# A change to a kernel

A Trainium2 kernel in raw Bass. Each change is traced through the code before it is run; then its result is given, and at the end why.

## The inputs

From the reference program:

~~~python
kernel_name = 'mk_hybrid_d1_jaxref_r8_3efc69'
~~~

The reference program's inputs, by name, type and shape:

~~~text
L0_attn_a_x: float32 [16, 256, 128]
L0_attn_a_Wq: float32 [128, 128]
L0_attn_a_bq: float32 [128]
L0_attn_a_Wk: float32 [128, 128]
L0_attn_a_bk: float32 [128]
L0_attn_a_Wv: float32 [128, 128]
L0_attn_a_bv: float32 [128]
L0_attn_a_Wo: float32 [128, 128]
L0_attn_a_bo: float32 [128]
L0_attn_a_nrope_freq: float32 [1]
L0_attn_b_attn_w: float32 [384, 128]
L0_attn_b_attn_b: float32 [384]
L0_attn_b_out_w: float32 [128, 128]
L0_attn_b_out_b: float32 [128]
L0_ffn_w1_w: float32 [512, 128]
L0_ffn_w1_s: float32 [512]
L0_ffn_w2_w: float32 [512, 128]
L0_ffn_w2_s: float32 [512]
L0_ffn_h1_w: float32 [512, 512]
L0_ffn_h1_s: float32 [512]
L0_ffn_h2_w: float32 [512, 512]
L0_ffn_h2_s: float32 [512]
L0_ffn_w3_w: float32 [128, 512]
L0_ffn_w3_s: float32 [128]
~~~

## The kernel

This version passes the check below. Parts that the changes do not touch are left out, as marked.

~~~python
from contextlib import ExitStack
import concourse.bass as bass
import numpy as np
from concourse import mybir
F32 = mybir.dt.float32
F32R = mybir.dt.float32r
BF16 = mybir.dt.bfloat16
I32 = mybir.dt.int32
ALU = mybir.AluOpType
ACT = mybir.ActivationFunctionType
AX = mybir.AxisListType
P = 128
# ... lines 13 to 15 left out
TILES = TOK // P
# ... lines 17 to 33 left out
COLS = {}
for _name, _n in (("s1", KC), ("s2", KC), ("h1s", KC), ("h2s", KC), ("b_content", 1), ("b_spatial", 1), ("b_swapped", 1),
                  ("bq_b", 1), ("bk_b", 1), ("freq", 1), ("exponent", 1), ("sign", 1), ("factor", 1), ("w3s", 1)):
    COLS[_name] = (sum(n for _, n in COLS.values()), _n)
N_COLS = sum(n for _, n in COLS.values())
# ... lines 39 to 43 left out
    def after(self, n):
        return Block(self.pair + (self.odd + n) // 2, (self.odd + n) % 2)
# ... lines 46 to 50 left out
def is_block(b, t):
    return isinstance(b.t, int) and b.t == t
def build(nc, io):
    ctx = ExitStack()
    with ctx:
# ... lines 56 to 60 left out
        banks5 = ctx.enter_context(nc.psum_tensor("banks5", [P, 5, 512], F32))
        banks = [banks5[:, i, :] for i in range(5)]
        banks3 = ctx.enter_context(nc.psum_tensor("banks3", [P, 3, 512], F32))
        X = sb("X", [P, B * T // P, E])
        ident = sb("ident", [P, P])
# ... lines 66 to 78 left out
        def col(name, i=0):
            at, _ = COLS[name]
# ... lines 81 to 97 left out
        def pool_constants(pool):
# ... lines 99 to 101 left out
            nc.gpsimd.memset(ident[:, :], 0.0).then_inc(s_const, 1)
            pool.wait_ge(s_const, 4)
            nc.gpsimd.affine_select(out=ident[:, :], in_=ident[:, :], compare_op=ALU.not_equal, fill=1.0,
                                    base=0, pattern=[[-1, P]], channel_multiplier=1).then_inc(s_const, 1)
        CONSTANTS = 5
        class Norm:
# ... lines 108 to 115 left out
            def dve(self, dve, b, first):
                self.dve_stats(dve, b)
                self.dve_apply(dve, b, first)
# ... lines 119 to 125 left out
            def dve_apply(self, dve, b, first):
                t = b.t
                dve.wait_ge(self.rstd, t + 1)
                if not first:
# ... lines 130 to 152 left out
            def pe(self, pe, b, bank):
                pe.wait_ge(self.xn, TILES * (b.t + 1))
                for s in range(TILES):
                    last = nc.tensor.transpose(bank[:, s * P:(s + 1) * P], xn[:, s, :], ident[:, :])
# ... lines 157 to 159 left out
        def mm(out, lhsT, rhs, start=True, stop=True):
            return nc.tensor.matmul(out, lhsT, rhs, start=start, stop=stop)
        def project(bank, w, xT):
            return mm(bank[:, :], w, xT)
        def token_major(bank, xT, w):
            for s in range(TILES):
                last = mm(bank[:, s * P:(s + 1) * P], xT[:, s * P:(s + 1) * P], w)
# ... lines 167 to 169 left out
        def wait(engine, semaphore, value):
            if not isinstance(value, int) or value > 0:
                engine.wait_ge(semaphore, value)
        LAST = BLOCKS - 1
        FIRST_BLOCK, SECOND_BLOCK = Block(0, 0), Block(0, 1)
# ... lines 175 to 195 left out
        def pool_b_constants(pool):
            nc.gpsimd.memset(constant_rows[:, :, :], 0.0).then_inc(s_cr, 1)
            nc.gpsimd.memset(ident_b[:, :], 0.0).then_inc(s_cp, 1)
            nc.gpsimd.memset(mask[:, :, :], 0.0).then_inc(s_cp, 1)
            pool.wait_ge(s_cr, 1)
            nc.gpsimd.memset(constant_rows[0:1, 1, :], 1.0).then_inc(s_cr, 1)
            pool.wait_ge(s_cp, 2)
            nc.gpsimd.affine_select(out=ident_b[:, :], in_=ident_b[:, :], compare_op=ALU.not_equal, fill=1.0,
                                    base=0, pattern=[[-1, P]], channel_multiplier=1).then_inc(s_cp, 1)
            nc.gpsimd.affine_select(out=mask[:, 0:3:2, :], in_=mask[:, 0:3:2, :], compare_op=ALU.is_ge, fill=MASKED,
                                    base=0, pattern=[[0, 2], [-1, P]], channel_multiplier=1).then_inc(s_cp, 1)
# ... lines 207 to 213 left out
        def attention_a(link):
# ... lines 215 to 238 left out
            o_bank = banks3[:, 2, :]
# ... lines 240 to 249 left out
            s_v = sem("a_v_product")
            s_st = sem("a_rope_straight")
            s_tu = sem("a_rope_turned")
# ... lines 253 to 257 left out
            s_vr = sem("a_v_ready")
# ... lines 259 to 263 left out
            s_pc = [sem(f"a_probabilities_copied{h}") for h in range(HA)]
            s_pv = sem("a_values_weighted")
            s_oc = sem("a_outputs_copied")
            s_y = sem("a_projected")
            s_bo = sem("a_bias_added_to_x")
            s_half = sem("a_x_updated_by_first_head")
            s_done = sem("a_x_updated")
            def sp_program(sp):
                sp.dma_start(wA[:, :, :], io["wA"].rearrange("p (w e) -> p w e", e=E)).then_inc(s_w, 16)
                sp.dma_start(X[:, TILES:2 * TILES, :], x_dram[:, TILES:2 * TILES, :]).then_inc(s_x1, 16)
                sp.dma_start(rows[:, :, :], io["rows"].rearrange("p (r e) -> p r e", e=E)).then_inc(s_in, 16)
                for n in (FIRST_BLOCK, SECOND_BLOCK):
                    ffn["sp_piece"](sp, n, True)
                sp.dma_start(X[:, 2 * TILES:, :], x_dram[:, 2 * TILES:, :]).then_inc(s_x2, 16)
                blocks = [Block(i // 2, i % 2) for i in range(BLOCKS)]
                for n in blocks:
                    sp_moves(sp, n)
                    if n.t >= 1:
                        for piece in blocks[2:4] if n.t == 1 else blocks[n.t + 2:n.t + 3]:
                            ffn["sp_piece"](sp, piece, False)
# ... lines 284 to 289 stand in the diff
                sp.wait_ge(s_co, t + 1)
                for i, to in enumerate((qT, kT)):
                    sp.dma_start(to[n.odd][0:P:2, :], content[HALF_P * i:HALF_P * (i + 1), :]).then_inc(s_mc, 16)
                sp.wait_ge(s_ro, t + 1)
                for i, to in enumerate((qT, kT)):
                    sp.dma_start(to[n.odd][1:P:2, :], spatial[HALF_P * i:HALF_P * (i + 1), :]).then_inc(s_ms, 16)
            def pool_tables(pool):
                nc.gpsimd.iota(posi[:, :], pattern=[[1, T]], base=0, channel_multiplier=0).then_inc(s_tab, 1)
                pool.wait_ge(s_cols, 16)
                pool.wait_ge(s_tabd, 3)
                nc.gpsimd.tensor_tensor(tcol[:, 3:4], tcol[:, 2:3], col("exponent"), ALU.pow).then_inc(s_tab, 1)
            def act_tables(act):
                act.wait_ge(s_cols, 16)
                nc.scalar.activation(tcol[:, 0:1], col("freq"), ACT.Exp, scale=-1.0).then_inc(s_taba, 1)
                act.wait_ge(s_tabd, 6)
                nc.scalar.activation(tab[1][:, :], tab[0][:, :], ACT.Sin).then_inc(s_taba, 1)
                nc.scalar.activation(tab[2][:, :], tab[3][:, :], ACT.Sin).then_inc(s_taba, 1)
            def dve_tables(dve):
                dve.wait_ge(s_cols, 16)
                nc.vector.tensor_tensor(b_content[:, :], col("b_content"), col("factor"), ALU.mult).then_inc(s_bc, 1)
# ... lines 310 to 314 left out
                nc.vector.tensor_scalar(tcol[:, 2:3], tcol[:, 4:5], SDT_L, MIN_L * BASE_FREQUENCY,
                                        ALU.mult, ALU.add).then_inc(s_tabd, 1)
            def dve_angles(dve):
                dve.wait_ge(s_tab, 2)
                nc.vector.tensor_copy(tab[1][:, :], posi[:, :]).then_inc(s_tabd, 1)
                dve.wait_ge(s_tabd, 4)
                nc.vector.tensor_scalar(tab[2][:, :], tab[1][:, :], tcol[:, 3:4], float(ANGLE_STEP / 2),
                                        ALU.mult, ALU.mult).then_inc(s_tabd, 1)
                dve.wait_ge(s_tabd, 5)
                nc.vector.tensor_scalar_min(tab[0][:, :], tab[2][:, :], BELOW_PI)
                nc.vector.tensor_scalar(tab[3][:, :], tab[2][:, :], -1.0, float(np.pi / 2),
                                        ALU.mult, ALU.add).then_inc(s_tabd, 1)
            def dve_products(dve):
                dve.wait_ge(s_taba, 3)
                dve.wait_ge(s_cols, 16)
                nc.vector.tensor_tensor(tab[0][:, :], tab[1][:, :], tab[2][:, :], ALU.mult).then_inc(s_tabd, 1)
                nc.vector.tensor_tensor(tab[3][:, :], tab[1][:, :], tab[1][:, :], ALU.mult).then_inc(s_tabd, 1)
                dve.wait_ge(s_tabd, 8)
                nc.vector.tensor_scalar(S[:, :], tab[0][:, :], col("sign"), 2.0, ALU.mult, ALU.mult).then_inc(s_tr, 1)
                nc.vector.tensor_scalar(tab[1][:, :], tab[3][:, :], col("factor"), -2.0,
# ... lines 335 to 342 stand in the diff
                project(misc, wA[:, W_SWAPPED, :], xnT[n.odd][:, :]).then_inc(s_wr, 1)
            def pe_content(pe, n):
                wait(pe, s_co, n.t)
                project(content_bank, wA[:, W_CONTENT, :], xnT[n.odd][:, :]).then_inc(s_wc, 1)
# ... lines 347 to 354 stand in the diff
                    pe.wait_ge(s_mc, 16 * MOVES * (b.t + 1))
                    pe.wait_ge(s_ms, 16 * MOVES * (b.t + 1))
                wait(pe, s_ex, UNITS * b.t + HA * s)
                for qt in range(2):
                    for h in range(HA):
                        at = slice(DA * h, DA * (h + 1))
                        last = mm(score[:, h, qt * T:(qt + 1) * T],
                                  qT[b.odd][at, s * T + qt * P:s * T + (qt + 1) * P],
                                  kT[b.odd][at, s * T:(s + 1) * T])
                last.then_inc(s_sc, 1)
            def pe_probT(pe, b, s, h):
                pe.wait_ge(s_ex, UNITS * b.t + HA * s + h + 1)
                wait(pe, s_pc[h], SEQS * b.t + s)
                for kc in range(2):
                    for qt in range(2):
                        last = nc.tensor.transpose(pT_bank[h][:, kc * T + qt * P:kc * T + (qt + 1) * P],
                                                   prob[s][:, h, qt, kc * P:(kc + 1) * P], ident[:, :])
                last.then_inc(s_pt[h], 1)
            def pe_pv(pe, b, s):
                for h in range(HA):
                    pe.wait_ge(s_pc[h], SEQS * b.t + s + 1)
                if s == 0:
                    wait(pe, s_oc, b.t)
                    pe.wait_ge(s_vr, b.t + 1)
                for kc in range(2):
                    for h in range(HA):
                        at = slice(DA * h, DA * (h + 1))
                        last = mm(o_bank[at, s * T:(s + 1) * T], v[b.odd][:, 2 * s + kc, at], probT[h][:, kc, :],
                                  start=kc == 0, stop=kc == 1)
                last.then_inc(s_pv, 1)
            def pe_out(pe, b, bank0=content_bank, bank1=spatial_bank):
                pe.wait_ge(s_oc, b.t + 1)
                for s in range(TILES):
                    for h, bank in enumerate((bank0, bank1)):
                        at = slice(DA * h, DA * (h + 1))
                        last = mm(bank[:, s * P:(s + 1) * P], oT[at, s * P:(s + 1) * P], wA[at, WO, :])
                last.then_inc(s_y, 1)
            def pe_body(pe, b, before, one, two):
                n1, n2 = b.after(1), b.after(2)
                nxt = link["next"]
                pe_scores(pe, b, 1)
                for h in range(HA):
                    pe_probT(pe, b, 0, h)
                if one:
                    pe_v(pe, n1)
                pe_pv(pe, b, 0)
                if before:
                    pe.wait_ge(s_co, b.t + 2)
                    pe.wait_ge(s_st, b.t + 2)
                    if two:
                        pe_out(pe, b.after(-1))
                    else:
                        pe.wait_ge(s_vr, BLOCKS)
                        pe_out(pe, b.after(-1), content_bank, misc)
                if one:
                    pe_scores(pe, n1, 0)
                if two:
                    pe_T(pe, n2)
                else:
                    nxt["pe_T"](pe, FIRST_BLOCK)
                for h in range(HA):
                    pe_probT(pe, b, 1, h)
                if two:
                    pe_swapped(pe, n2)
                    if before:
                        pe.wait_ge(s_half, b.t)
                    pe_content(pe, n2)
                    if before:
                        pe.wait_ge(s_done, b.t)
                    pe_spatial(pe, n2)
                else:
                    pe.wait_ge(s_done, b.t)
                    ffn["pe_total"](pe)
# ... lines 428 to 445 stand in the diff
            def pe_last(pe, parts):
                nxt = link["next"]
                pe_scores(pe, LAST_BLOCK, 1)
                for h in range(HA):
                    pe_probT(pe, LAST_BLOCK, 0, h)
                nxt["pe_gate"](pe, FIRST_BLOCK, 0, parts)
                pe_pv(pe, LAST_BLOCK, 0)
                pe_out(pe, LAST_BLOCK.after(-1), pT_bank[0], pT_bank[1])
                pe.wait_ge(s_ex, UNITS * BLOCKS)
                nxt["pe_gate"](pe, FIRST_BLOCK, 1, parts)
                pe.wait_ge(s_done, BLOCKS - 1)
                for h in range(HA):
                    pe_probT(pe, LAST_BLOCK, 1, h)
                nxt["pe_gate"](pe, FIRST_BLOCK, 2, parts)
                pe_pv(pe, LAST_BLOCK, 1)
                nxt["pe_T"](pe, SECOND_BLOCK)
                nxt["pe_gate"](pe, FIRST_BLOCK, 3, parts)
            def pe_tail(pe, at, c):
                if (at, c) == ("first", 0):
                    pe.wait_ge(link["next"]["split_written"], 2)
                    pe_out(pe, LAST_BLOCK, o_bank, spatial_bank)
# ... lines 467 to 469 left out
            def act_content(act, n):
                act.wait_ge(s_wc, n.t + 1)
                wait(act, s_mc, 16 * MOVES * n.t)
                nc.scalar.activation(content[:, :], content_bank[:, :], ACT.Identity, bias=b_content[:, :],
                                     scale=col("factor")).then_inc(s_co, 1)
            def act_exp(act, b, s):
                act.wait_ge(s_nm, SEQS * b.t + s + 1)
                wait(act, s_in_, b.t - 1)
                for h in range(HA):
                    wait(act, s_pt[h], SEQS * (b.t - 1) + s + 1)
# ... lines 480 to 484 left out
            def act_probT(act, b, s, h):
                act.wait_ge(s_pt[h], SEQS * b.t + s + 1)
                wait(act, s_pv, SEQS * b.t + s)
                nc.scalar.activation(probT[h][:, :, :], pT_bank[h][:, :].rearrange("p (k q) -> p k q", k=2),
                                     ACT.Copy).then_inc(s_pc[h], 1)
            def act_out(act, b):
                act.wait_ge(s_pv, SEQS * (b.t + 1))
                wait(act, s_y, b.t)
                nc.scalar.activation(oT[:, :], o_bank[:, :], ACT.Copy).then_inc(s_oc, 1)
            def act_body(act, b, before, one, two):
                n1, n2 = b.after(1), b.after(2)
# ... lines 496 to 498 left out
                if two and not is_block(b, 0):
                    ffn["beside"]["act"](act, n2)
                for h in range(HA):
                    act_probT(act, b, 0, h)
                act_exp(act, b, 1)
                if two:
                    norm.act_apply(act, n2)
                    act_xT(act, n2)
                for h in range(HA):
                    act_probT(act, b, 1, h)
                if not two:
                    nxt["act_xhi"](act, FIRST_BLOCK)
                if one:
                    act_exp(act, n1, 0)
                if two:
                    act_content(act, n2)
                if is_block(b, 0):
                    ffn["beside"]["act"](act, n2)
            def act_program(act):
                act_xT(act, FIRST_BLOCK)
                nc.scalar.preload_act_table(ACT.Exp)
# ... lines 520 to 529 stand in the diff
                act_out(act, LAST_BLOCK.after(-1))
                for h in range(HA):
                    act_probT(act, LAST_BLOCK, 0, h)
                nxt["act_tanh"](act, FIRST_BLOCK, 0)
                act_exp(act, LAST_BLOCK, 1)
                nxt["act_tanh"](act, FIRST_BLOCK, 1)
                for h in range(HA):
                    act_probT(act, LAST_BLOCK, 1, h)
                nxt["act_tanh"](act, FIRST_BLOCK, 2)
                act_out(act, LAST_BLOCK)
                nxt["act_xhi"](act, SECOND_BLOCK)
                nxt["act_tanh"](act, FIRST_BLOCK, 3)
            def as_seqs(ap):
                return ap.rearrange("p (s t) -> p s t", s=SEQS)
            def dve_swapped(dve, n):
                dve.wait_ge(s_wr, n.t + 1)
                wait(dve, s_ro, n.t)
                nc.vector.scalar_tensor_tensor(
                    out=as_seqs(turned[:, :]), in0=as_seqs(misc[:, :]), scalar=col("b_swapped"),
                    in1=S[:, :].unsqueeze(1).to_broadcast([P, SEQS, T]), op0=ALU.add, op1=ALU.mult).then_inc(s_tu, 1)
            def dve_spatial(dve, n):
                dve.wait_ge(s_ws, n.t + 1)
                wait(dve, s_ro, n.t)
                nc.vector.scalar_tensor_tensor(
                    out=as_seqs(straight[:, :]), in0=as_seqs(spatial_bank[:, :]), scalar=col("b_spatial"),
                    in1=C[:, :].unsqueeze(1).to_broadcast([P, SEQS, T]), op0=ALU.add, op1=ALU.mult).then_inc(s_st, 1)
            def dve_v(dve, n):
                dve.wait_ge(s_v, n.t + 1)
                nc.vector.tensor_tensor(v[n.odd][:, :, :], tiles_of(misc), row4("bv"), ALU.add).then_inc(s_vr, 1)
            def dve_max(dve, b, s):
                dve.wait_ge(s_sc, SEQS * b.t + s + 1)
                wait(dve, s_ex, UNITS * (b.t - 1) + HA * (s + 1))
                nc.vector.reduce_max(nm[s][:, :, :], score[:, :, :].rearrange("p h (q k) -> p h q k", q=2),
                                     AX.X, negate=True).then_inc(s_nm, 1)
# ... lines 564 to 570 left out
                for s in range(TILES):
                    x = X[:, bass.ds(TILES * b.t + s, 1), :]
                    last = nc.vector.scalar_tensor_tensor(
                        out=x, in0=tiles_of(bank)[:, s:s + 1, :], scalar=inv[b.odd][:, s // 2, h, s % 2:s % 2 + 1],
                        in1=x, op0=ALU.mult, op1=ALU.add)
                last.then_inc(s_done if h else s_half, 1)
            def dve_body(dve, b, before, one, two):
                n1, n2 = b.after(1), b.after(2)
                nxt = link["next"]
                if two:
                    norm.dve_stats(dve, n2)
                else:
                    ffn["beside"]["dve"](dve, n1)
                    ffn["dve_total"](dve)
                    nxt["norm"].dve_stats(dve, FIRST_BLOCK)
                dve_max(dve, b, 1)
                if one:
                    dve_v(dve, n1)
                if not two:
                    norm.dve_free(dve)
# ... lines 591 to 632 stand in the diff
                nxt = link["next"]
                dve_max(dve, LAST_BLOCK, 1)
                nxt["norm"].dve_stats(dve, b1)
                dve_inverse(dve, LAST_BLOCK.after(-1))
                nxt["dve_gate"](dve, b0, 0)
                for h in range(HA):
                    dve_update(dve, LAST_BLOCK.after(-1), h, pT_bank[h])
                nxt["dve_gate"](dve, b0, 1)
                nxt["dve_gate"](dve, b0, 2)
                nxt["norm"].dve_apply(dve, b1, False)
                nxt["dve_gate"](dve, b0, 3)
                nxt["dve_xlo"](dve, b1)
            def dve_tail(dve, c):
                if c == 0:
                    dve_inverse(dve, LAST_BLOCK)
                    dve_update(dve, LAST_BLOCK, 0, o_bank)
                    dve_update(dve, LAST_BLOCK, 1, spatial_bank)
            def pool_rope(pool, n):
                pool.wait_ge(s_st, n.t + 1)
                pool.wait_ge(s_tu, n.t + 1)
                wait(pool, s_ms, 16 * MOVES * n.t)
                nc.gpsimd.tensor_tensor(spatial[:, :], straight[:, :], turned[:, :], ALU.add).then_inc(s_ro, 1)
            def pool_body(pool, b, before, one, two):
                if two:
                    norm.pool(pool, b.after(2), True)
                    norm.pool_shift(pool, b.after(2))
# ... lines 659 to 669 stand in the diff
                    ffn["beside"]["pool"](pool, b.after(2))
# ... lines 671 to 680 stand in the diff
                nxt = link["next"]
                pool.wait_ge(s_nm, SEQS * BLOCKS)
                nc.gpsimd.tensor_tensor(xblk(LAST), xblk(LAST), row4("bo"), ALU.add).then_inc(s_bo, 1)
                nxt["norm"].pool(pool, b1)
                for c in range(KC):
                    nxt["pool_hlo"](pool, b0, c)
            return Stage(done=s_done, sp=sp_program, act_tables=act_tables, act=act_program, dve_tables=dve_tables,
                         dve=dve_program, dve_tail=dve_tail, pool_tables=pool_tables, pool=pool_program, pe=pe_program,
                         pe_last=pe_last, pe_tail=pe_tail, act_tail=lambda act, c: None, pool_tail=lambda pool, c: None)
        ffn = {}
        GENERAL = ((0, 0), (0, 1), (1, 0))
        WHOLE = ((0, 0), (0, 1))
        def ffn_weights():
            whi = sb("whi", [P, WCOLS], F32R)
            wlo = sb("wlo", [P, WCOLS], F32R)
            piece = 704
            stage = sb("w_stage", [P, 2, piece])
            s_w = [sem(f"f_weights_loaded{i}") for i in range(2)]
            s_hi = sem("f_weights_hi")
            s_lo = sem("f_weights_lo")
# ... lines 701 to 723 left out
            def dve_piece(dve, b):
                dve.wait_ge(s_lo, b.t + 1)
                wait(dve, s_sm, b.t)
# ... lines 727 to 729 left out
            def dve_scales(dve):
# ... lines 731 to 742 left out
            def pe_total(pe):
                pe.wait_ge(s_cnt, 1)
                pe.wait_ge(s_sc, 3)
                mm(banks[1][0:1, 0:1], some_row[:, :], ones[:, :]).then_inc(s_all, 1)
            ffn["beside"] = {"act": act_piece, "dve": dve_piece, "pool": pool_piece}
            ffn.update(flag=flag, s_flag=s_flag, whi=whi, wlo=wlo, s_lo=s_lo, n=n, sc=sc, s_sc=s_sc)
            at = 0
            for name, k, m in (("w1", 1, HID), ("w2", 1, HID), ("h1", KC, HID), ("h2", KC, HID), ("w3", KC, E)):
                ffn[name] = [w[:, at:at + k * m].rearrange("p (k m) -> p k m", k=k) for w in (whi, wlo)]
                at += k * m
            ffn.update(dve_total=dve_total, dve_flag=dve_flag, pe_total=pe_total, dve_scales=dve_scales, sp_piece=sp_piece)
        def feed_forward(layer, link):
# ... lines 755 to 760 left out
            th, uu, hf, gf, yT, sc = (ffn[k] for k in ("th", "u", "hf", "gf", "yT", "sc"))
# ... lines 762 to 782 left out
            def product(out, w, x, kcs, sl, parts):
                terms = [(w[i][:, kc, sl], x[j][kc]) for kc in range(kcs) for i, j in parts]
                for n, (l, r) in enumerate(terms):
                    last = mm(out, l, r, start=n == 0, stop=n == len(terms) - 1)
                return last
            def pe_gate(pe, n, c, parts, pair=None):
# ... lines 789 to 796 left out
                elif c >= 2:
                    pe.wait_ge(s_hf[c % 2], 2 * t + c // 2)
                sl = slice(c * P, (c + 1) * P)
                product(a_bank[slot][:, :], ffn["w1"], x, 1, sl, parts)
                product(b_bank[slot][:, :], ffn["w2"], x, 1, sl, parts).then_inc(s_ab, 1)
            def pe_hidden(pe, b, second, parts, beside=None):
                t = b.t
                x = (g1hi, g1lo) if second else (hhi[b.odd], hlo[b.odd])
                w = ffn["h2" if second else "h1"]
                ready = s_glo if second else s_hlo
                for c in range(KC):
                    pe.wait_ge(s_ghi[c % 2], 4 * t + 2 * second + c // 2)
                    for kc in range(KC):
                        if c == 0:
                            pe.wait_ge(ready[kc % 2], (4 * t if second else 2 * t) + kc // 2 + 1)
                        for n, (i, j) in enumerate(parts):
                            last = mm(z_bank[c % 2], w[i][:, kc, c * P:(c + 1) * P], x[j][:, kc, :],
                                      start=kc == 0 and n == 0, stop=kc == KC - 1 and n == len(parts) - 1)
                    last.then_inc(s_z, 1)
                    if beside:
                        beside(c)
            def pe_down(pe, b, parts):
                t = b.t
                for kc in range(KC):
                    pe.wait_ge(s_glo[kc % 2], 4 * t + 2 + kc // 2 + 1)
                    for n, (i, j) in enumerate(parts):
                        last = mm(y_bank, ffn["w3"][i][:, kc, :], (g2hi, g2lo)[j][:, kc, :],
                                  start=kc == 0 and n == 0, stop=kc == KC - 1 and n == len(parts) - 1)
                last.then_inc(s_y, 1)
            def pe_yT(pe, b):
                pe.wait_ge(s_ys, b.t + 1)
                for s in range(TILES):
                    last = nc.tensor.transpose(y_bank[:, s * P:(s + 1) * P], yT[:, s * P:(s + 1) * P], ident[:, :])
                last.then_inc(s_yt, 1)
            def pe_T(pe, n):
                norm.pe(pe, n, t_bank)
            def pe_blocks(pe, parts):
                prev, nxt = link["prev"], link["next"]
                def body(pe, b, before, one, two):
                    n1, n2 = b.after(1), b.after(2)
                    def beside_first(c):
                        if one:
                            pe_gate(pe, n1, c, parts)
                        if is_block(b, 0):
                            prev["pe_tail"](pe, "first", c)
                        if nxt:
                            nxt["pe_front"](pe, b, "first", c)
                    def beside_second(c):
                        if before and c == 0:
                            pe_yT(pe, b.after(-1))
                        if two and c == 2:
                            pe_T(pe, n2)
# ... lines 849 to 883 left out
            def act_body(act, b, before, one, two):
                nxt = link["next"]
                n1, n2 = b.after(1), b.after(2)
                for c in range(KC):
                    act_gelu(act, b, False, c)
                    if one:
                        act_tanh(act, n1, c)
                    if nxt:
                        nxt["act_front"](act, b, "first", c)
# ... lines 893 to 900 left out
            def act_down(act, b):
                act.wait_ge(s_y, b.t + 1)
                wait(act, s_yt, b.t)
# ... lines 904 to 935 left out
            def dve_body(dve, b, before, one, two):
                prev, nxt = link["prev"], link["next"]
                n1, n2 = b.after(1), b.after(2)
                for c in range(KC):
                    if nxt:
                        nxt["dve_front"](dve, b, "first", c)
                    if one:
                        dve_gate(dve, n1, c)
# ... lines 944 to 982 left out
            def pool_body(pool, b, before, one, two):
                prev, nxt = link["prev"], link["next"]
                for c in range(KC):
                    pool_glo(pool, b, False, c)
                    for gate in GATES_BEHIND[c]:
                        if gate == KC - 1 and is_block(b, 0):
                            prev["pool_tail"](pool, "first")
# ... lines 990 to 993 left out
                    if nxt:
                        nxt["pool_front"](pool, b, "first", c)
# ... lines 996 to 1006 left out
            return Stage(done=s_done, norm=norm, products=s_z, hi_written=s_ghi, gates_read=s_hf, split_written=s_xlo,
                         pe_T=pe_T, pe_gate=pe_gate, pe_blocks=pe_blocks, pe_tail=pe_tail, act_xhi=act_xhi,
                         act_tanh=act_tanh, act=act_program, act_tail=act_tail, dve_xlo=dve_xlo, dve_gate=dve_gate, dve_hlo=dve_hlo,
                         dve=dve_program, dve_tail=dve_tail, dve_down=dve_down, pool_hlo=pool_hlo, pool=pool_program)
        def attention_b(link):
# ... lines 1012 to 1031 left out
            o_bank = banks3[:, 2, :]
# ... lines 1033 to 1036 left out
            s_hi, s_lo, s_vr = sem("b_hi_ready"), sem("b_lo_ready"), sem("b_v_ready")
            s_st = [sem(f"b_rows_stored{i}") for i in range(2)]
            s_ld = [[sem(f"b_rows_loaded{half}_{i}") for i in range(2)] for half in range(HALVES)]
# ... lines 1040 to 1044 left out
            s_ml = [[sem(f"b_max_rows_loaded{half}_{i}") for i in range(2)] for half in range(HALVES)]
# ... lines 1046 to 1074 left out
            def pe_T(pe, n):
                norm.pe(pe, n, misc)
# ... lines 1077 to 1082 left out
            def pe_v(pe, n, tiles=range(TILES)):
                for s in tiles:
                    last = mm(misc[:, s * P:(s + 1) * P], xnT[n.odd][:, s * P:(s + 1) * P], wB[:, WV, :])
                if s == TILES - 1:
                    last.then_inc(s_v, 1)
# ... lines 1088 to 1090 left out
            def pe_first(pe, m, n, pairs):
# ... lines 1092 to 1096 left out
                for p in pairs:
                    wait(pe, s_red, UNITS * m.t + PAIRS * n - p)
                for qt, into in ((1, slice(P, 3 * P)), (0, slice(0, P))):
                    for p in pairs:
                        for j in (2 * p, 2 * p + 1):
                            mm(first_pass[:, j, into], q[rows_of(j), g, at + qt * P:at + (qt + 1) * P],
                               k[rows_of(j), g, at:at + (qt + 1) * P], start=qt == 1, stop=False)
                for p in pairs:
                    for j in (2 * p, 2 * p + 1):
                        out = first_pass[:, j, 0:3 * P].rearrange("p (c k) -> p c k", c=3)
                        last = mm(out[:, 0:3:2, :], ident_b[:, :], mask[:, 0:3:2, :], start=False, stop=True)
                    last.then_inc(s_p1, 1)
            def pe_maxT(pe, m, half):
                pe.wait_ge(s_mx, 2 * (HALVES * m.t + half + 1))
                for s in range(SEQS):
                    for qt in range(2):
                        tile = 2 * s + qt
                        last = nc.tensor.transpose(misc[0:2 * GROUPS, tile * P:(tile + 1) * P],
                                                   mx[half][:, s, qt, :, :], ident[:, :])
# ... lines 1116 to 1118 left out
            def pe_second(pe, b, n, p):
# ... lines 1120 to 1124 left out
                else:
                    wait(pe, s_ex, UNITS * b.t + PAIRS * n + p)
# ... lines 1127 to 1129 left out
                for i, j in heads:
                    out = banks2[:, i, 0:3 * P].rearrange("p (c q) -> p c q", c=3)
                    mm(out[:, 0:3:2, :], ks[b.odd][rows_of(j), g, at:at + P], qs[b.odd][rows_of(j), g, at:at + T])
                for i, j in heads:
                    last = mm(banks2[:, i, P:2 * P], ks[b.odd][rows_of(j), g, at + P:at + T],
                              qs[b.odd][rows_of(j), g, at + P:at + T])
                last.then_inc(s_p2, 1)
            def pe_values(pe, b, n):
# ... lines 1138 to 1141 left out
                if s == 0:
                    wait(pe, s_oc, GROUPS * b.t + g)
                if n == 0:
                    pe.wait_ge(s_vr, b.t + 1)
                for kc in range(2):
                    for j in range(GROUPS):
                        pr = prob[n % 2][:, j // 2, :, j % 2, :]
                        last = mm(o_bank[QUART * j:QUART * j + REP, s * T + kc * P:(s + 1) * T],
# ... lines 1150 to 1152 left out
            def pe_values_in_parts(pe, b, n):
# ... lines 1154 to 1156 left out
                for p, done in ((0, s_pv0), (1, s_pv)):
                    pe.wait_ge(s_ms, UNITS * b.t + PAIRS * n + p + 1)
                    for kc in range(2):
                        for j in (2 * p, 2 * p + 1):
                            pr = prob[n % 2][:, p, :, j % 2, :]
                            last = mm(o_bank[QUART * j:QUART * j + REP, s * T + kc * P:(s + 1) * T],
# ... lines 1163 to 1165 left out
            def pe_step(pe, b, n, before, one, two, parts=None):
                prev, nxt = link["prev"], link["next"]
                n1, n2 = b.after(1), b.after(2)
# ... lines 1169 to 1174 left out
                if one:
                    pe_first(pe, n1, n, (1,))
# ... lines 1177 to 1181 left out
                if one:
                    pe_first(pe, n1, n, (0,))
                if is_block(b, 0) and n == 1:
                    pe.wait_ge(prev["done"], BLOCKS)
                if not one and n > 2:
                    if n == 3:
                        pe.wait_ge(nxt["split_written"], 1)
                    for _ in range(2):
                        mm(misc[:, :], ident_b[:, :], mask[:, :, :].rearrange("p g k -> p (g k)"))
                if n:
                    pe_values(pe, b, n - 1)
                elif before:
# ... lines 1194 to 1199 left out
                if not one and n == T_AT:
                    pe.wait_ge(s_nm, HALVES * BLOCKS)
                    nxt["pe_T"](pe, FIRST_BLOCK)
                if not one and n in GATE_AT:
                    nxt["pe_gate"](pe, FIRST_BLOCK, GATE_AT[n], parts, HEAD_PAIR)
            def pe_between(pe, b, n, before, two):
                n1, n2 = b.after(1), b.after(2)
# ... lines 1207 to 1209 left out
                if two and n == T_AT:
                    pe.wait_ge(s_nm, HALVES * (b.t + 1))
                    pe_T(pe, n2)
# ... lines 1213 to 1216 left out
                if n == V_AT:
# ... lines 1218 to 1221 left out
                    pe_v(pe, n1, range(TILES // 2))
                if n == V_AT + 1:
                    pe_v(pe, n1, range(TILES // 2, TILES))
                if n == MAX0_AT:
                    pe.wait_ge(s_vr, b.t + 2)
                    pe_maxT(pe, n1, 0)
# ... lines 1228 to 1235 left out
            def pe_front(pe, b, at, c):
                if is_block(b, LAST - 1):
                    if at == "first" and c == 1:
                        pe.wait_ge(s_wB, 16)
                        pe.wait_ge(link["prev"]["split_written"], BLOCKS)
                        pe_T(pe, FIRST_BLOCK)
                    if at == "first" and c == 2:
                        pe_q(pe, FIRST_BLOCK)
                    if at == "first" and c == 3:
                        pe_k(pe, FIRST_BLOCK)
                    if at == "second" and c == 0:
                        pe.wait_ge(s_lo, 2)
                        pe_v(pe, FIRST_BLOCK)
                    if at == "second" and c == 2:
                        pe.wait_ge(s_vr, 1)
                        pe_T(pe, SECOND_BLOCK)
                    if at == "second" and c == 3:
                        pe_q(pe, SECOND_BLOCK)
                if is_block(b, LAST) and (at, c) == ("first", 0):
                    pe_k(pe, SECOND_BLOCK)
                if is_block(b, LAST):
                    if at == "first" and c == 0:
# ... lines 1258 to 1260 left out
                    pe_first(pe, FIRST_BLOCK, c if at == "first" else HALF + c, (1, 0))
# ... lines 1262 to 1269 left out
            def pe_last(pe, parts):
# ... lines 1271 to 1276 left out
                nxt["pe_T"](pe, SECOND_BLOCK)
            def pe_tail(pe, at, c):
                if (at, c) == ("second", KC - 1):
                    pe.wait_ge(s_oc, GROUPS * BLOCKS)
                    pe_out(pe, LAST_BLOCK, o_bank)
# ... lines 1282 to 1284 left out
            def act_hi(act, n, k):
                act.wait_ge(s_k if k else s_q, n.t + 1)
                wait(act, s_st[1 - n.odd], STORES * (n.pair + n.odd))
                nc.scalar.activation(split["k_hi" if k else "q_hi"][:, :], misc[:, :], ACT.Identity,
                                     bias=col("bk_b" if k else "bq_b")).then_inc(s_hi, 1)
            def act_exp(act, b, n, p):
# ... lines 1291 to 1293 left out
                elif p == 0:
                    wait(act, s_pv, STEPS * b.t + n - 1)
# ... lines 1296 to 1298 left out
            def act_out(act, b, g):
                act.wait_ge(s_pv, STEPS * b.t + SEQS * (g + 1))
                if g == 0:
                    wait(act, s_os, 16 * b.t)
                nc.scalar.activation(o_sb[:, g, :], o_bank[:, :], ACT.Copy).then_inc(s_oc, 1)
            def act_max(act, m, half):
                act.wait_ge(s_mt, HALVES * m.t + half + 1)
                wait(act, s_ml[half][1 - m.odd], 16 * (m.pair + m.odd))
# ... lines 1307 to 1312 left out
            def act_body(act, b, before, one, two):
                prev, nxt = link["prev"], link["next"]
                n1, n2 = b.after(1), b.after(2)
                for n in range(STEPS):
# ... lines 1317 to 1327 left out
                    if one and n == MAX0_AT:
                        act_max(act, n1, 0)
# ... lines 1330 to 1332 left out
                    if one and n == MAX0_AT:
                        act_max_rows(act, n1, 0)
# ... lines 1335 to 1347 left out
                if not one:
                    act_out(act, b, GROUPS - 1)
                    nxt["act_tanh"](act, FIRST_BLOCK, KC - 1, HEAD_PAIR)
                    nxt["act_xhi"](act, SECOND_BLOCK)
            def act_front(act, b, at, c):
                if is_block(b, LAST - 1):
                    n, c0 = (FIRST_BLOCK, 1) if at == "first" else (SECOND_BLOCK, 2)
# ... lines 1355 to 1358 left out
                if is_block(b, LAST) and (at, c) == ("first", 0):
                    act_hi(act, SECOND_BLOCK, 1)
# ... lines 1361 to 1374 left out
            def dve_v(dve, n):
                dve.wait_ge(s_v, n.t + 1)
                nc.vector.tensor_tensor(
                    va[n.odd][:, :, :, 0:DB], misc[:, :].rearrange("p (s h d) -> p s h d", s=TILES, h=HB),
                    row4("bv_b").rearrange("p s (h d) -> p s h d", h=HB), ALU.add).then_inc(s_vr, 1)
# ... lines 1380 to 1386 left out
            def dve_max(dve, m, half):
                dve.wait_ge(s_red, UNITS * m.t + UNITS // HALVES * (half + 1))
                wait(dve, s_mt, HALVES * (m.t - 1) + half + 1)
                part = seg[:, 2 * half:2 * half + 2, :, :, :]
                nc.vector.tensor_copy(mx[half][:, :, 0, :, :].rearrange("p s j g -> p g s j"),
                                      part[:, :, :, :, 0]).then_inc(s_mx, 1)
                nc.vector.tensor_tensor(mx[half][:, :, 1, :, :].rearrange("p s j g -> p g s j"),
                                        part[:, :, :, :, 1], part[:, :, :, :, 2], ALU.max).then_inc(s_mx, 1)
# ... lines 1395 to 1401 left out
            def dve_body(dve, b, before, one, two):
                prev, nxt = link["prev"], link["next"]
                n1, n2 = b.after(1), b.after(2)
                three = two and not is_block(b, LAST - 2)
                dve_max(dve, b, 1)
                for n in range(STEPS):
                    if is_block(b, 0) and n == 0:
                        norm.dve_stats(dve, n2)
                    elif two and n == 0:
# ... lines 1411 to 1413 left out
                    if one:
                        dve_first(dve, n1, n, (1,))
# ... lines 1416 to 1419 left out
                    if one and n == V_AT + 1:
                        dve_v(dve, n1)
                    if one and before and n == OUT_AT:
                        dve_down(dve, b.after(-1))
                    if one:
                        dve_first(dve, n1, n, (0,))
# ... lines 1426 to 1429 left out
                    if one and n == MAX0_AT - 2:
                        dve_max(dve, n1, 0)
# ... lines 1432 to 1436 left out
                    if not one and n == T_AT:
                        nxt["dve_xlo"](dve, FIRST_BLOCK)
                        nxt["norm"].dve_stats(dve, SECOND_BLOCK)
# ... lines 1440 to 1444 left out
                if not one:
                    nxt["norm"].dve_apply(dve, SECOND_BLOCK, False)
# ... lines 1447 to 1449 left out
                    nxt["dve_xlo"](dve, SECOND_BLOCK)
            def dve_front(dve, b, at, c):
# ... lines 1452 to 1457 left out
                if is_block(b, LAST - 1) and at == "first" and c == 3:
                    dve_lo(dve, FIRST_BLOCK, 0)
                    norm.dve_stats(dve, SECOND_BLOCK)
                if is_block(b, LAST - 1) and at == "between":
                    dve_lo(dve, FIRST_BLOCK, 1)
                if is_block(b, LAST - 1) and at == "second":
                    norm.dve_apply(dve, SECOND_BLOCK, False)
                    dve_v(dve, FIRST_BLOCK)
                    nc.vector.memset(va[1][:, :, :, DB:], 1.0).then_inc(s_c, 1)
                    dve_lo(dve, SECOND_BLOCK, 0)
                if is_block(b, LAST) and (at, c) == ("first", 0):
                    dve_lo(dve, SECOND_BLOCK, 1)
                if is_block(b, LAST) and at == "first":
                    dve_first(dve, FIRST_BLOCK, c, (1, 0))
                    if c == KC - 1:
                        dve_max(dve, FIRST_BLOCK, 0)
# ... lines 1474 to 1480 left out
            def dve_tail(dve, c):
                if c == 0:
                    dve_inverse(dve, LAST_BLOCK)
                if c == KC:
                    dve_down(dve, LAST_BLOCK, o_bank)
# ... lines 1486 to 1499 left out
            def pool_body(pool, b, before, one, two):
                nxt = link["next"]
                for n in range(STEPS):
# ... lines 1503 to 1512 left out
                    if not one and n == 3:
                        nxt["norm"].pool(pool, SECOND_BLOCK)
# ... lines 1515 to 1519 left out
            def pool_front(pool, b, at, c):
                if is_block(b, LAST - 2) and (at, c) == ("second", 1):
                    norm.pool(pool, FIRST_BLOCK)
                if is_block(b, LAST - 1) and (at, c) == ("first", KC - 1):
                    norm.pool(pool, SECOND_BLOCK)
# ... lines 1525 to 1529 left out
            def pool_tail(pool, c):
                if c == "first":
# ... lines 1532 to 1540 left out
            def sp_store_rows(sp, n, v, name):
                dram, parts = (q_dram, ("hi", "lo", "hi")) if name == "q" else (k_dram, ("hi", "hi", "lo"))
                sp.wait_ge(s_lo, v[f"{name}_lo"])
                for c, part in enumerate(parts):
                    sp.dma_start(dram[n.odd].ap()[:, c, :, :], split[f"{name}_{part}"][:, :].bitcast(F32))\
# ... lines 1546 to 1578 left out
            def sp_body(sp, b, before, one, two):
                n1, n2 = b.after(-1), b.after(2)
                out_at = out_values(sp, n1) if before else None
                rows_at = rows_values(sp, n2) if two else None
                if before:
                    sp_out_store(sp, n1, out_at)
# ... lines 1585 to 1588 left out
                if before:
                    sp_inverse_store(sp, n1, out_at)
                if two:
                    sp_store_rows(sp, n2, rows_at, "k")
                if before:
                    sp_inverse_load(sp, n1, out_at)
                if two:
                    sp_load_rows(sp, n2, rows_at, False)
            def sp_program(sp):
                sp.wait_ge(s_i, 16 * 4)
                for n in (FIRST_BLOCK, SECOND_BLOCK):
# ... lines 1600 to 1615 left out
        for name, made in (("th", "tanh"), ("u", "gate"), ("hf", "hidden"), ("gf", "gelu")):
            ffn[name] = [sb(f"f_{made}{i}", [P, TOK]) for i in range(2)]
# ... lines 1618 to 1629 left out
        links = [{"prev": None, "next": None} for _ in range(4)]
# ... lines 1631 to 1634 left out
        ffn["yT"] = sb("f_yT", [P, TOK])
# ... lines 1636 to 1649 left out
        def pe_load_flag(pe):
            pe.wait_ge(ffn["s_lo"], ffn["n"])
            pe.wait_ge(ffn["s_flag"], 1)
            ffn["flag_value"] = pe.value_load(ffn["flag"][0:1, 0:1], min_val=0, max_val=P * WCOLS)
        ffn["pe_load_flag"] = pe_load_flag
        def pe_either(pe, program):
            with pe.If(ffn["flag_value"] == 0):
# ... lines 1657 to 1661 left out
        def _(sp):
# ... lines 1663 to 1668 left out
        def _(act):
# ... lines 1670 to 1674 left out
        def _(dve):
# ... lines 1676 to 1680 left out
        def _(pool):
# ... lines 1682 to 1686 left out
        def _(pe):
# ... lines 1688 to 1740 left out
~~~

## The check

Each version is built for the chip and then run in the instruction-level simulator with its race detector on. The run must end, and the outputs must be finite and agree with the reference within bounds. A version can fail by a data race, a semaphore race, a deadlock, NaN or inf, wrong values, a read of memory that it has not written, or a refusal by the build. The simulator fills memory that was never written with NaN and refuses most reads of bytes that still belong to an earlier tile.

## Change 1, to the kernel above

~~~diff
--- before.py
+++ after.py
@@ -284,6 +284,7 @@
             UNITS = SEQS * HA
             MOVES = 2
             HALF_P = P // 2
+            WARM = 12
             def sp_moves(sp, n):
                 t = n.t
                 wait(sp, s_sc, SEQS * (t - 1))
@@ -335,8 +336,11 @@
                                         ALU.mult, ALU.mult).then_inc(s_tabd, 1)
                 dve.wait_ge(s_tabd, 9)
                 nc.vector.tensor_scalar_add(C[:, :], tab[1][:, :], col("factor")).then_inc(s_tr, 1)
-            def pe_T(pe, n):
-                wait(pe, s_vr, n.t)
+            def pe_T(pe, n, first=False):
+                if first:
+                    wait(pe, s_tu, n.t)
+                else:
+                    wait(pe, s_vr, n.t)
                 norm.pe(pe, n, misc)
             def pe_swapped(pe, n):
                 pe.wait_ge(s_xT, n.t + 1)
@@ -347,8 +351,8 @@
             def pe_spatial(pe, n):
                 wait(pe, s_st, n.t)
                 project(spatial_bank, wA[:, W_SPATIAL, :], xnT[n.odd][:, :]).then_inc(s_ws, 1)
-            def pe_v(pe, n):
-                pe.wait_ge(s_tu, n.t + 1)
+            def pe_v(pe, n, behind=1):
+                pe.wait_ge(s_tu, n.t + behind)
                 token_major(misc, xnT[n.odd][:, :], wA[:, WV, :]).then_inc(s_v, 1)
             def pe_scores(pe, b, s):
                 if s == 0:
@@ -428,18 +432,20 @@
                 pe_pv(pe, b, 1)
             def pe_program(pe):
                 pe.wait_ge(s_const, CONSTANTS)
+                b0, b1 = FIRST_BLOCK, SECOND_BLOCK
+                for _ in range(WARM):
+                    mm(o_bank[:, 0:P], ident[:, :], ident[:, :])
+                pe_T(pe, b0)
                 pe.wait_ge(s_w, 16)
-                b0, b1 = FIRST_BLOCK, SECOND_BLOCK
-                pe_T(pe, b0)
                 pe_swapped(pe, b0)
                 pe_spatial(pe, b0)
                 pe_content(pe, b0)
-                pe_v(pe, b0)
-                pe_T(pe, b1)
-                pe_scores(pe, b0, 0)
+                pe_T(pe, b1, True)
                 pe_swapped(pe, b1)
                 pe_spatial(pe, b1)
+                pe_scores(pe, b0, 0)
                 pe_content(pe, b1)
+                pe_v(pe, b0, 2)
                 pe_body(pe, b0, False, True, True)
                 run_inner(pe, pe_body)
                 ffn["pe_load_flag"](pe)
@@ -520,10 +526,10 @@
                 act.wait_ge(s_bc, 1)
                 act_content(act, FIRST_BLOCK)
                 act_xT(act, SECOND_BLOCK)
-                ffn["beside"]["act"](act, FIRST_BLOCK)
+                for n in (FIRST_BLOCK, SECOND_BLOCK):
+                    ffn["beside"]["act"](act, n)
+                act_content(act, SECOND_BLOCK)
                 act_exp(act, FIRST_BLOCK, 0)
-                act_content(act, SECOND_BLOCK)
-                ffn["beside"]["act"](act, SECOND_BLOCK)
                 act_body(act, FIRST_BLOCK, False, True, True)
                 run_inner(act, act_body)
                 nxt = link["next"]
@@ -591,42 +597,41 @@
                     nxt["norm"].dve_apply(dve, FIRST_BLOCK, True)
                 if before:
                     dve_inverse(dve, b.after(-1))
-                if two and not is_block(b, 0):
-                    ffn["beside"]["dve"](dve, n1)
+                if two:
+                    ffn["beside"]["dve"](dve, b if is_block(b, 0) else n1)
                 if before:
                     dve_update(dve, b.after(-1), 0, content_bank)
                 if one:
                     dve_max(dve, n1, 0)
                 if before:
                     dve_update(dve, b.after(-1), 1, spatial_bank if two else misc)
+                else:
+                    ffn["beside"]["dve"](dve, n1)
                 if two:
                     dve_swapped(dve, n2)
                     dve_spatial(dve, n2)
                 else:
                     ffn["dve_flag"](dve)
                     nxt["dve_xlo"](dve, FIRST_BLOCK)
-                if is_block(b, 0):
-                    ffn["beside"]["dve"](dve, b)
-                    ffn["beside"]["dve"](dve, n1)
             def dve_program(dve):
                 b0, b1 = Block(0, 0), Block(0, 1)
                 dve.wait_ge(s_x0, 16)
                 norm.dve_stats(dve, b0)
                 dve_angles(dve)
                 norm.dve_apply(dve, b0, True)
-                dve_products(dve)
                 dve.wait_ge(s_x1, 16)
                 norm.dve_stats(dve, b1)
+                dve_products(dve)
                 dve.wait_ge(s_tr, 2)
                 dve_swapped(dve, b0)
                 dve_spatial(dve, b0)
                 norm.dve_apply(dve, b1, False)
+                ffn["dve_scales"](dve)
+                dve_swapped(dve, b1)
+                dve_spatial(dve, b1)
+                dve_max(dve, b0, 0)
                 dve.wait_ge(s_in, 16)
                 dve_v(dve, b0)
-                ffn["dve_scales"](dve)
-                dve_max(dve, b0, 0)
-                dve_swapped(dve, b1)
-                dve_spatial(dve, b1)
                 dve.wait_ge(s_x2, 16)
                 dve_body(dve, b0, False, True, True)
                 run_inner(dve, dve_body)
@@ -659,11 +664,10 @@
                 nc.gpsimd.tensor_tensor(xblk(b.t), xblk(b.t), row4("bo"), ALU.add).then_inc(s_bo, 1)
                 if not two:
                     link["next"]["norm"].pool(pool, FIRST_BLOCK)
+                if two and not is_block(b, 0):
+                    ffn["beside"]["pool"](pool, b.after(2))
                 if is_block(b, 0):
-                    ffn["beside"]["pool"](pool, b)
-                    ffn["beside"]["pool"](pool, b.after(1))
-                elif two:
-                    ffn["beside"]["pool"](pool, b.after(2))
+                    pool_b_constants(pool)
                 if two:
                     pool_rope(pool, b.after(2))
                 if is_block(b, 0):
@@ -671,10 +675,11 @@
             def pool_program(pool):
                 b0, b1 = Block(0, 0), Block(0, 1)
                 norm.pool(pool, b0)
-                pool_b_constants(pool)
                 norm.pool(pool, b1)
                 pool_rope(pool, b0)
                 pool_rope(pool, b1)
+                for n in (b0, b1):
+                    ffn["beside"]["pool"](pool, n)
                 pool.wait_ge(s_in, 16)
                 pool_body(pool, b0, False, True, True)
                 run_inner(pool, pool_body)
~~~

### Trace

1. The hunks, in the diff's order.
- `WARM = 12`: a new constant.
- `pe_T` gains `first`. With it the wait is `s_tu >= n.t`, otherwise `s_vr >= n.t`. The bank is `misc`.
- `pe_v` gains `behind`. The wait is `s_tu >= n.t + behind`; it writes `misc` and increments `s_v`.
- `pe_program`: twelve matmuls into `o_bank[:, 0:P]`. `pe_T(b0)` goes above the `s_w` wait. `pe_v(b0, 2)` moves to the end of the prologue, and scores of b0 come after spatial of b1.
- `act_program`: both weight pieces and `act_content(SECOND_BLOCK)` now precede `act_exp(FIRST_BLOCK, 0)`.
- `dve_body`: the places of the pieces change for block 0.
- `dve_program`: `dve_products` follows the stats of b1. `dve_scales`, swapped and spatial of b1, and `dve_max(b0, 0)` now precede `dve_v(b0)`.
- `pool_body` and `pool_program`: `pool_b_constants` and the pieces of b0 and b1 change places.

2. Warm-up matmuls. Is `ident` written before the read? `pe.wait_ge(s_const, CONSTANTS)` needs 5, and the last `affine_select` on `ident` gives the fifth increment after a wait for 4. The operands are SBUF F32 and the output is 128 fp32 columns of one PSUM bank, which is legal. The first other writer of `o_bank` is `pe_pv(b0, 0)` on the same engine. The Trainium skill's PSUM page says matmuls start and complete in program order, so these writes land in issue order. `pe_pv` starts each group with `start=kc == 0`, so no leftover is summed.

3. `misc` through the prologue, in PE order.
- `pe_T(b0)`: `wait(pe, s_vr, 0)` is skipped, and `misc` is fresh. `act_xT` reads it.
- `pe_swapped(b0)`: `pe.wait_ge(s_xT, 1)`, so the copy out is done. It writes `misc`; `dve_swapped(b0)` reads it and increments `s_tu` to 1.
- `pe_T(b1, True)`: `s_tu >= 1`, so that read is finished.
- `pe_swapped(b1)`: `s_xT >= 2`, so ACT's second copy is finished. `dve_swapped(b1)` raises `s_tu` to 2.
- `pe_v(b0, 2)`: `s_tu >= 0 + 2`, so the read of swapped b1 is finished. It writes `misc` and `s_v` becomes 1.
Up to here each write of `misc` follows the previous reader. The outstanding reader is now `dve_v(b0)`, which increments `s_vr` to 1.

4. What is the next write of `misc`, and does it follow `dve_v(b0)`? `pe_body(b0, False, True, True)` runs:
- `pe_scores(b0, 1)`: the `s == 0` block is skipped, then `wait(pe, s_ex, UNITS*0 + HA*1)`, so `s_ex >= 2`.
- `pe_probT(b0, 0, h)`: `s_ex >= 1` and `s_ex >= 2`; the `s_pc[h]` wait has value 0 and is skipped.
- `pe_v(pe, n1)` with n1 = b1 and the default `behind=1`: `s_tu >= 1 + 1 = 2`, already satisfied since `pe_v(b0, 2)`. It overwrites all of `misc`.
No wait on `s_vr` stands between the two `pe_v` calls. Before the change `pe_T(b1)` stood after `pe_v(b0)` and waited for `s_vr >= 1`; that wait has gone with the reordering.

5. Does `s_ex >= 2` order it by another path? `act_exp(b0, 0)` waits `act.wait_ge(s_nm, 1)`. Its other printed waits have values -1 for `s_in_`, and SEQS*(-1)+1 for `s_pt[h]`, none positive. `s_nm = 1` comes from `dve_max(b0, 0)`. In the new `dve_program` the order is `dve_max(dve, b0, 0)`, `dve.wait_ge(s_in, 16)`, `dve_v(dve, b0)`. So the increment seen by ACT precedes `dve_v(b0)` on the vector queue, and says nothing of its completion. Formerly `dve_v` stood before `dve_max`.

6. Could an ACT instruction before `act_exp(b0, 0)` carry the order? Directly before it stand the two weight pieces and `act_content(SECOND_BLOCK)`. The last waits for `s_wc >= 2` and `s_mc` of block 0, from PE and the DMA of content rows; neither depends on `dve_v(b0)`. The body of `act_piece` is left out. The vector side of the pieces runs in `dve_body(b0)` after `dve_max(b0, 1)`, which waits for `s_sc >= 2`, hence `pe_scores(b0, 1)`, hence `act_exp(b0, 0)`. A wait of the piece on that vector work would therefore be a cycle, not an ordering. Between `dve_v(b0)` and `dve_max(b0, 1)` the printed vector program has only `norm.dve_stats(b2)`, whose consumer on ACT sits in `act_body`, after `act_exp(b0, 0)`.

7. The finding: `dve_v(b0)` reads PSUM bank `misc` while `pe_v(b1)` may write it. `dve_v(b0)` also depends on the `rows` load through `s_in`, so it can be late. The skill's PSUM page says the hardware neither arbitrates nor stalls for a tensor write against a vector read of one bank and quadrant; it raises a collision and the reader mostly gets wrong data. No semaphore orders these two.

8. Later trips. For b1 the body calls `pe_v(b2)` with `s_tu >= 3`. The previous writer of `misc` is `pe_swapped(b2)` in the body of b0, read by `dve_swapped(b2)`, which raises `s_tu` to 3. Before that `pe_T(b2)` waits `s_vr >= 2`. A middle trip and the last are thus in order; only the first trip lacks its guard.

9. Could the prologue hang before step 7? PE scores of b0 need `s_mc` and `s_ms` of 32. The rows come after `act_content(b0)` and `pool_rope(b0)`, which needs `s_st` and `s_tu` of 1, both from DVE before anything of b1's scores. `pe_content(b1)` waits `s_co >= 1`, given. ACT's `act_content(b1)` waits for `s_wc >= 2`, which follows the scores of b0 and needs no later ACT step. `dve_swapped(b1)` and `dve_spatial(b1)` need `s_ro >= 1`. `dve_max(b0, 0)` needs `s_sc >= 1`, before `pe_v(b0)`, and `dve_v(b0)` needs `s_v` afterwards. No cycle appears in the printed waits; those of the pieces and of `dve_scales` are left out.

10. Remaining moves. In `dve_body(b0)` the pieces still run b0 then b1; for later blocks `n1` once, and the last body still takes its piece in the branch above. Pool runs pieces b0, b1 in the prologue, then b2 in the body of block 0, as the counts of `s_lo` want. `pool_b_constants` still precedes every attention-B use, with its own semaphores; whether its memory is shared with earlier buffers is in lines left out. `dve_products` after the stats of b1 keeps its waits on `s_taba` and `s_tabd`.

11. Weighing. The missing `s_vr` order between `pe_v(b0)`'s reader and `pe_v(b1)` holds on every schedule as an unordered pair, at the first body. If the timing happened to favour the reader, the values would be right, but a detector of unordered accesses should still report it. A hang or wrong values elsewhere has no support in the printed lines. The forecast is a data race on `misc`.

Verdict before the run: it fails with a data race (chance of passing: 5 in 100).

### Result

The version failed with a data race.

~~~text
PsumBankConflict: PSUM bank conflict (core 0): PE WRITE(banks5) and the earlier DVE READ(banks5) both use PSUM bank 1, partitions 0-31, and nothing orders them: the earlier instruction is DVE instruction #46 and engine PE is only synchronized with DVE instructions through #45.
Prior Instruction I-2207 : DVE TensorTensor wait:S[a_v_product]>=1 out=[dt.float32@a_v0_set:[[512, 128], [1, 512]]] in=[dt.float32@banks5_set+512:[[2560, 128], [1, 512]], dt.float32@rows_set:[[512, 128], [0, 4], [1, 128]]] op=AluOpType.add  update:S[a_v_ready]++1
Current Instruction I-5470 :  PE Matmult wait:S[a_rope_turned]>=2 out=[dt.float32@banks5_set+512:[[2560, 128], [1, 128]]] in=[dt.float32@wA_set+384:[[640, 128], [1, 128]], dt.float32@xnT1_set:[[512, 128], [1, 128]]] start_tensor_calc=True stop_tensor_calc=True tile_size=(128, 128) tile_position=(0, 0) 
~~~

## Trying a fix

Step 4 of the trace found this fault. The earlier DVE instruction #46 is `dve_v(b0)` reading `misc`, bank 1 of `banks5`; the PE matmul waiting for `a_rope_turned` >= 2 is `pe_v(b1)`, synchronized with DVE only through #45. A wait for `s_vr >= n.t` in `pe_v` supplies the order.

~~~diff
--- before.py
+++ after.py
@@ -353,4 +353,5 @@
                 project(spatial_bank, wA[:, W_SPATIAL, :], xnT[n.odd][:, :]).then_inc(s_ws, 1)
             def pe_v(pe, n, behind=1):
+                wait(pe, s_vr, n.t)
                 pe.wait_ge(s_tu, n.t + behind)
                 token_major(misc, xnT[n.odd][:, :], wA[:, WV, :]).then_inc(s_v, 1)
~~~

For b0 the new wait is skipped; for b1 it needs `s_vr >= 1`, given by `dve_v(b0)` from `s_v >= 1` and the `rows` load, both issued before it, so no cycle arises. In later bodies the preceding `pe_T` already waited for the same count. The remaining risk lies in left-out lines: the buffers behind `pool_b_constants` and the waits of the moved weight pieces, where a second race or a hang may have been hidden. Chance of passing: 83 in 100.

The patched version passed the check.

The pass confirms that the added `s_vr` wait orders `pe_v(b1)` after `dve_v(b0)` and that no hang follows in the simulator; the patched version was not run on a chip. The patch cures the fault and keeps the whole reordering. It gives up no permitted overlap: `pe_v(b1)` may not write `misc` while `dve_v(b0)` reads it, and `pe_pv(b0, 0)`, next on PE, waits for `s_vr >= 1` anyway. The printed lines show no other place to mend.

## Why change 1 failed

The skill's PSUM page gives the rule: a matmul write and a VectorE read of one bank and quadrant are not arbitrated, so a semaphore has to order them. In the passing kernel `pe_T(b1)` stood between `pe_v(b0)` and `pe_v(b1)` and supplied that order with `wait(pe, s_vr, n.t)`, value 1. Change 1 puts `pe_T(b1)` ahead of `pe_v(b0)` and lets it wait on `s_tu`. The wait left in `pe_v(b1)`, `s_tu >= 2`, is already met before `pe_v(b0)` writes, so it says nothing of `dve_v(b0)`.

If the two overlap on a chip, the run ends with an error and the reader mostly gets wrong data; the overlap itself is not run.

The trace in hindsight. The forecast was right. Step 4 decided it, and step 5 closed the side path through `s_nm`; both hold.

Steps 6 and 9 lean on the left-out bodies of the pieces, step 9 also on that of `dve_scales`, and step 10 on left-out lines for the memory behind `pool_b_constants`. The failing result settles step 6. The pass of the patched version settles, in the simulator, step 9's question of a hang and step 10's of shared memory.

To carry over. When a producer into a shared PSUM bank is moved behind other users of that bank, check that the next writer is ordered after the moved producer's own reader, by its own wait, by an earlier wait on its queue or through another engine. A wait whose count is already met before the moved producer runs does not give that order.
